# A change to a kernel

A Trainium2 kernel in raw Bass. Each change is traced through the code before it is run; then its result is given, and at the end why.

## The inputs

From the reference program:

~~~python
kernel_name = 'mk_xattn_ffn_d4_seqx_r8_1363f0'
~~~

The reference program's inputs, by name, type and shape:

~~~text
x: float32 [16, 128, 256]
ctx_2048: float32 [16, 128, 256]
mask_1xSxS2_ff0: float32 [1, 128, 128]
mask_BxS2_ff1: float32 [16, 128]
L0_xattn_Wq: float32 [256, 2048]
L0_xattn_bq: float32 [2048]
L0_xattn_Wk: float32 [256, 512]
L0_xattn_bk: float32 [512]
L0_xattn_Wv: float32 [256, 512]
L0_xattn_bv: float32 [512]
L0_xattn_Wo: float32 [2048, 256]
L0_xattn_qn_w: float32 [128]
L0_xattn_kn_w: float32 [128]
L0_ffn_w_gate: float32 [256, 1024]
L0_ffn_w_up: float32 [256, 1024]
L0_ffn_w_down: float32 [1024, 256]
L1_xattn_Wq: float32 [256, 256]
L1_xattn_bq: float32 [256]
L1_xattn_Wk: float32 [256, 256]
L1_xattn_bk: float32 [256]
L1_xattn_Wv: float32 [256, 256]
L1_xattn_bv: float32 [256]
L1_xattn_Wqf: float32 [64, 16]
L1_xattn_Wkf: float32 [64, 16]
L1_xattn_Wo: float32 [256, 256]
L1_xattn_bo: float32 [256]
L1_ffn_wg_router: float32 [32, 256]
L1_ffn_w_gate: float32 [32, 256, 176]
L1_ffn_w_up: float32 [32, 256, 176]
L1_ffn_w_down: float32 [32, 176, 256]
L1_ffn_ws_gate: float32 [256, 352]
L1_ffn_ws_up: float32 [256, 352]
L1_ffn_ws_down: float32 [352, 256]
L2_xattn_wq: float32 [256, 256]
L2_xattn_bq: float32 [256]
L2_xattn_wkv: float32 [512, 256]
L2_xattn_bkv: float32 [512]
L2_xattn_wp: float32 [256, 256]
L2_xattn_bp: float32 [256]
L2_ffn_w_gating: float32 [2, 256, 1024]
L2_ffn_w_linear: float32 [1024, 256]
L3_xattn_Wq: float32 [512, 256]
L3_xattn_Wk: float32 [256, 64]
L3_xattn_Wv: float32 [256, 64]
L3_xattn_Wsk: float32 [256, 64]
L3_xattn_Wsv: float32 [256, 64]
L3_xattn_Wo: float32 [256, 256]
L3_ffn_gate_w: float32 [1024, 256]
L3_ffn_gate_b: float32 [1024]
L3_ffn_val_w: float32 [1024, 256]
L3_ffn_val_b: float32 [1024]
L3_ffn_out_w: float32 [256, 1024]
L3_ffn_out_b: float32 [256]
~~~

## The kernel

This version passes the check below. Parts that the changes do not touch are left out, as marked.

~~~python
import concourse.bass as bass
from concourse import mybir
from contextlib import ExitStack
F32 = mybir.dt.float32
BF16 = mybir.dt.bfloat16
FP8 = mybir.dt.float8e4
I32 = mybir.dt.int32
U32 = mybir.dt.uint32
ALU = mybir.AluOpType
ACT = mybir.ActivationFunctionType
AX = mybir.AxisListType
B, S, H = 16, 128, 256
P = 128
T = B * S
HC = H // P
# ... lines 16 to 36 left out
        self.sem = ctx.enter_context(nc.semaphore(name))
        self.per, self.credit = per, credit
        if isinstance(ctx, Stage):
            ctx.sems.append(self.sem)
    def at(self, t, k=0):
        value = t * self.per + (self.credit + k + 1)
        assert not isinstance(value, int) or value > 0
        return value
def tile_cols(t, width, count=1):
    return bass.ds(t * width, width * count)
def layernorm(nc, mem, name, keep=False, loads=None):
    ctx = Stage(nc)
    with ctx:
        def sb(what, shape, dt=F32):
            return ctx.enter_context(nc.sbuf_tensor(f"{name}_{what}", shape, dt))
        mean, diff, var, rstd, shift = (sb(w, [P, B]) for w in ("mean", "diff", "var", "rstd", "shift"))
        xn = sb("xn", [P, 4, H])
        turned = [ctx.enter_context(nc.psum_tensor(f"{name}_turned{j}", [P, H], F32)) for j in range(4)]
# ... lines 55 to 109 left out
    NH, NKV, D = 16, 4, 128
# ... lines 111 to 114 left out
        def sb(what, shape, dt=F32):
            return ctx.enter_context(nc.sbuf_tensor(f"ga_{what}", shape, dt))
        def bank(what):
            return ctx.enter_context(nc.psum_tensor(f"ga_{what}", [P, 512], F32))
        def signal(what, per=1, credit=0):
            return Signal(ctx, nc, f"ga_{what}", 2 * per, credit)
        w = mem.ga
        xt, ct = sb("xt", [P, 2, HC, P]), sb("ct", [P, 2, HC, P])
        v = sb("v", [P, 2, NKV * D])
        k_tok, k_rms = sb("k_tok", [P, NKV * D]), sb("k_rms", [P, NKV * D])
        kt = sb("kt", [P, 2, NKV, P])
        q_tok = sb("q_tok", [P, 2, G * D])
        qt = sb("qt", [P, 2, G * P])
# ... lines 128 to 130 left out
        score = sb("score", [P, 2, G * P])
# ... lines 132 to 137 left out
        turned, turned_p, mixed, summed = bank("turned"), bank("turned_p"), bank("mixed"), bank("summed")
        scored = [bank(f"scored{j}") for j in range(2)]
# ... lines 140 to 156 left out
        exped = signal("exped", NKV, 2)
# ... lines 158 to 161 left out
        mixed_s = signal("mixed", NKV, 8)
        out_moved = signal("out_moved", NKV, 1)
        summed_s = signal("summed", NKV, 4)
        added = signal("added", 1, 1)
        stat = signal("stat", 1)
        ready = signal("ready")
        LAST = 2 * NKV - 1
        def number(n, last=False):
# ... lines 170 to 225 left out
                def project(t, m, lhs, weight):
                    pe.wait_ge(tok.sem, tok.at(t, m - 2))
                    for c in range(HC):
                        last = pe.matmul(proj[m % 2][:, :], lhs[:, c, :], weight[:, c, :], start=(c == 0), stop=(c == HC - 1))
                    last.then_inc(projected.sem, 1)
# ... lines 231 to 370 left out
                def add(t, b):
                    row = mem.x_tile(t * 2 + b)
                    dve.wait_ge(summed_s.sem, summed_s.at(t, NKV * b + NKV - 1))
                    dve.tensor_tensor(row, row, summed[:, 0:H], ALU.add).then_inc(added.sem, 1)
                    dve.wait_ge(added.sem, added.at(t, b))
                    dve.bn_stats(mem.stats_tile(t * 2 + b), row).then_inc(stat.sem, 1)
# ... lines 377 to 464 left out
    I = 1024
# ... lines 466 to 469 left out
        def sb(what, shape, dt=F32):
            return ctx.enter_context(nc.sbuf_tensor(f"sf_{what}", shape, dt))
        def bank(what):
            return ctx.enter_context(nc.psum_tensor(f"sf_{what}", [P, 512], F32))
        def signal(what, per=1, credit=0):
            return Signal(ctx, nc, f"sf_{what}", per, credit)
# ... lines 476 to 488 left out
        turned = [bank(f"turned{j}") for j in range(2)]
        down = bank("down")
# ... lines 491 to 498 left out
        turn = signal("turn", 2, 2)
        moved = signal("moved", 2, 2)
        downed = signal("downed", 1, 1)
        added = signal("added", 1, 1)
# ... lines 503 to 621 left out
    NH, D, F = 16, 16, 64
    TG = 4
    GT = TG * P
    D1 = D + 1
# ... lines 626 to 628 left out
        def sb(what, shape, dt=F32):
            return ctx.enter_context(nc.sbuf_tensor(f"la_{what}", shape, dt))
        def bank(what):
            return ctx.enter_context(nc.psum_tensor(f"la_{what}", [P, 512], F32))
        def signal(what, per=1, credit=0):
            return Signal(ctx, nc, f"la_{what}", per, credit)
        w = mem.la
        ct = sb("ct", [P, HC, GT])
        qt, kt = sb("qt", [P, HC, GT]), sb("kt", [P, HC, GT])
# ... lines 638 to 641 left out
        own = sb("own", [P, FC, 2, D1])
# ... lines 643 to 648 left out
        value, pair, mix, turned = bank("value"), bank("pair"), bank("mix"), bank("turned")
        NP = 2 * HC + FC
        ready = signal("ready", 4)
# ... lines 652 to 656 left out
        valued = signal("valued", TG, 1)
        v_moved = signal("v_moved", TG, 1)
        paired = signal("paired", TG, 1)
        kv_moved = signal("kv_moved", TG, 1)
        mixed_s = signal("mixed", TG, 1)
        z_step = signal("z_step", 2 * TG)
        normed = signal("normed", TG, 1)
        turn = signal("turn", TG, 1)
        t_moved = signal("t_moved", TG, 1)
        summed = signal("summed", TG, 1)
        biased = signal("biased", TG)
        added = signal("added", TG, 1)
# ... lines 669 to 689 left out
                    def project(n, pairs):
                        pe.wait_ge(moved.sem, moved.at(t, n - 2))
                        for c, (lhs, rhs) in enumerate(pairs):
                            last = pe.matmul(proj[n % 2][:, :], lhs, rhs, start=(c == 0), stop=(c == len(pairs) - 1))
                        last.then_inc(projected.sem, 1)
# ... lines 695 to 835 left out
        def sb(what, shape, dt=F32):
            return ctx.enter_context(nc.sbuf_tensor(f"mr_{what}", shape, dt))
        def bank(what):
            return ctx.enter_context(nc.psum_tensor(f"mr_{what}", [P, 512], F32))
# ... lines 840 to 845 left out
        row = sb("row", [P, 1])
        chosen = sb("chosen", [P, TOPK, B, NE], BF16)
        picks, before = sb("picks", [P, B, NE], BF16), sb("before", [P, B, NE], BF16)
        tri, ones = sb("tri", [P, P], BF16), sb("ones", [P, P], BF16)
        count, tiles, ends, first = (sb(x, [P, NE]) for x in ("count", "tiles", "ends", "first"))
# ... lines 851 to 860 left out
        exped = Signal(ctx, nc, "mr_exped")
        step = Signal(ctx, nc, "mr_step")
        ready = Signal(ctx, nc, "mr_ready")
# ... lines 864 to 968 left out
def moe_dispatch(nc, mem, A):
    RINGS = STAGED
    ctx = Stage(nc)
    with ctx:
        def sb(what, shape, dt=F32):
            return ctx.enter_context(nc.sbuf_tensor(f"md_{what}", shape, dt))
        def bank(what):
            return ctx.enter_context(nc.psum_tensor(f"md_{what}", [P, 512], F32))
        def signal(what, per=1, credit=0):
            return Signal(ctx, nc, f"md_{what}", per, credit)
# ... lines 979 to 990 left out
        turned, down = bank("turned"), bank("down")
        scattered = mem.scattered
        ready = signal("ready")
# ... lines 994 to 998 left out
        turn = signal("turn")
        moved = signal("moved")
        downed = signal("downed")
        added = signal("added")
# ... lines 1003 to 1021 left out
        with nc.Block() as block:
# ... lines 1023 to 1116 left out
            def _(dve):
# ... lines 1118 to 1127 left out
                def add(t):
                    dve.wait_ge(downed.sem, downed.at(t))
                    row = mem.x[:, t, :]
                    dve.tensor_tensor(row, row, down[:, 0:H], ALU.add).then_inc(added.sem, 1)
# ... lines 1132 to 1153 left out
def moe_experts(nc, mem):
    KC = 2
    ctx = Stage(nc)
    with ctx:
        def sb(what, shape, dt=F32):
            return ctx.enter_context(nc.sbuf_tensor(f"me_{what}", shape, dt))
        def bank(what):
            return ctx.enter_context(nc.psum_tensor(f"me_{what}", [P, 512], F32))
        def signal(what, per=1, credit=0):
            return Signal(ctx, nc, f"me_{what}", per, credit)
# ... lines 1164 to 1171 left out
        both = [bank(f"both{j}") for j in range(2)]
        turned_x = [bank(f"turned_x{j}") for j in range(2)]
        down = [bank(f"down{j}") for j in range(2)]
# ... lines 1175 to 1188 left out
        downed = signal("downed", 1, RING)
        y_moved = signal("y_moved", 1, 2)
        LAST = SLOT_TILES - 1
        with nc.Block() as block:
# ... lines 1193 to 1219 left out
            def _(pe):
# ... lines 1221 to 1244 left out
                def go_down(i, j, place):
# ... lines 1246 to 1353 left out
def moe_combine(nc, mem):
    GROUPS = 4
    ctx = Stage(nc)
    with ctx:
        rows = ctx.enter_context(nc.sbuf_tensor("mc_rows", [P, SUMS, B, H], F32))
        read = [Signal(ctx, nc, f"mc_read{g}") for g in range(GROUPS)]
        added = Signal(ctx, nc, "mc_added", per=SUMS)
        stat = Signal(ctx, nc, "mc_stat")
        GT = B // GROUPS
        with nc.Block() as block:
# ... lines 1364 to 1369 left out
            def _(dve):
                for t in range(B):
                    row = mem.x[:, t, :]
# ... lines 1373 to 1378 left out
def quantized_layernorm(nc, mem, name, values, loads=None):
    dt = F32 if values else BF16
    ctx = Stage(nc)
    with ctx:
        def sb(what, shape, dt=F32):
            return ctx.enter_context(nc.sbuf_tensor(f"{name}_{what}", shape, dt))
        mean, diff, var, rstd, shift, top, scale = (sb(w, [P, B]) for w in ("mean", "diff", "var", "rstd", "shift", "top", "scale"))
        xn, shifted, rounded = sb("xn", [P, B, H]), sb("shifted", [P, 4, H]), sb("rounded", [P, 4, H], dt)
        turned = [ctx.enter_context(nc.psum_tensor(f"{name}_turned{j}", [P, H], dt)) for j in range(4)]
# ... lines 1388 to 1391 left out
        topped = Signal(ctx, nc, f"{name}_topped", per=4)
# ... lines 1393 to 1398 left out
        with nc.Block() as block:
# ... lines 1400 to 1408 left out
            def _(dve):
# ... lines 1410 to 1420 left out
                with dve.Fori(0, B // 4) as t:
# ... lines 1422 to 1425 left out
                    for j in range(4):
                        dve.wait_ge(normed.sem, normed.at(t, j))
                        dve.tensor_reduce(top[:, bass.ds(t * 4 + j, 1)], mem.tile(xn, t * 4 + j), AX.X, ALU.max,
                                          apply_absolute_value=True).then_inc(topped.sem, 1)
                dve.wait_ge(topped.sem, B)
                if values:
# ... lines 1432 to 1437 left out
                with dve.Fori(0, B // 4) as t:
# ... lines 1439 to 1442 left out
                    for j in range(4):
# ... lines 1444 to 1446 left out
                        if values:
                            dve.tensor_scalar(rounded[:, j, :], shifted[:, j, :], ROUND, mem.x_step[:, one],
                                              ALU.subtract, ALU.mult).then_inc(xn_ready.sem, 1)
                        else:
                            dve.tensor_scalar(rounded[:, j, :], shifted[:, j, :], ROUND, None, ALU.subtract).then_inc(xn_ready.sem, 1)
                    dve.wait_ge(xn_ready.sem, xn_ready.at(t, 3))
            @block.tensor
            def _(pe):
                pe.sem_inc(turn_done.sem, 4)
                ident = mem.ident if values else mem.ident16
                with pe.Fori(0, B // 4) as t:
                    for j in range(4):
                        pe.wait_ge(xn_ready.sem, xn_ready.at(t, j))
                        pe.wait_ge(moved.sem, moved.at(t, j - 4))
                        for c in range(HC):
                            last = pe.transpose(turned[j][:, c * P:(c + 1) * P], rounded[:, j, c * P:(c + 1) * P], ident[:, :])
                        last.then_inc(turn_done.sem, 1)
            @block.scalar
            def _(act):
                act.sem_inc(moved.sem, 4)
                with act.Fori(0, B // 4) as t:
                    for j in range(4):
                        act.wait_ge(turn_done.sem, turn_done.at(t, j))
                        act.activation(xnt[:, :, bass.ds((t * 4 + j) * P, P)],
                                       turned[j][:, :].rearrange("p (c s) -> p c s", c=HC), ACT.Copy).then_inc(moved.sem, 1)
class QuantizedWeights:
    def __init__(self, nc, ctx, mem, name, pairs, loaded):
        def sb(what, shape, dt=F32):
            return ctx.enter_context(nc.sbuf_tensor(f"{name}_{what}", shape, dt))
        self.pairs, self.ident, self.loaded = pairs, mem.ident, loaded
        self.top, self.step_of, self.per = (sb(w, [P, len(pairs), HC]) for w in ("top", "step_of", "per"))
        self.shifted, self.rounded = sb("shifted", [P, len(pairs), HC, H]), sb("rounded", [P, len(pairs), HC, H])
        self.turned = ctx.enter_context(nc.psum_tensor(f"{name}_turned", [P, 512], F32))
        self.step = Signal(ctx, nc, f"{name}_step")
        self.turn = Signal(ctx, nc, f"{name}_turn")
        self.moved = Signal(ctx, nc, f"{name}_moved")
    def vector(self, dve, i):
# ... lines 1484 to 1497 left out
        for c in range(HC):
            dve.tensor_scalar(self.rounded[:, i, c, :], self.shifted[:, i, c, :], ROUND, step_of[:, i, c:c + 1], ALU.subtract, ALU.mult).then_inc(step.sem, 1)
    def tensor(self, pe, i):
        pe.wait_ge(self.step.sem, 7 * i + 7)
        if i > 0:
            pe.wait_ge(self.moved.sem, i)
        for c in range(HC):
            for r in range(HC):
                block = c * HC + r
                last = pe.transpose(self.turned[:, block * P:(block + 1) * P], self.rounded[:, i, r, c * P:(c + 1) * P], self.ident[:, :])
        last.then_inc(self.turn.sem, 1)
    def scalar(self, act, i):
        _, target = self.pairs[i]
        act.wait_ge(self.turn.sem, i + 1)
        act.activation(target[:, :, :].rearrange("p c n -> p (c n)"), self.turned[:, :], ACT.Copy).then_inc(self.moved.sem, 1)
def quantized_attention(nc, mem):
    NH, D = 16, 16
# ... lines 1515 to 1521 stand in the diff
            return ctx.enter_context(nc.sbuf_tensor(f"qa_{what}", shape, dt))
        def bank(what):
            return ctx.enter_context(nc.psum_tensor(f"qa_{what}", [P, 512], F32))
# ... lines 1525 to 1543 stand in the diff
        qk_moved = signal("qk_moved", 4, 4)
        spread = signal("spread", HC, 2 * HC)
        valued = signal("valued", 1, 2)
# ... lines 1547 to 1594 stand in the diff
                            for c in range(HC):
# ... lines 1596 to 1612 stand in the diff
                    for h in range(UH):
                        last = pe.transpose(turned[k % 2][:, h * P:(h + 1) * P], probs[:, k % 2, h, :], mem.ident[:, :])
                    last.then_inc(turn.sem, 1)
                def mix_up(t, j, k):
                    if k == 0:
                        pe.wait_ge(v_moved.sem, v_moved.at(t, j))
# ... lines 1619 to 1660 stand in the diff
                t = B // 2 - 1
# ... lines 1662 to 1674 stand in the diff
                    act.wait_ge(spread.sem, spread.at(t, HC * (j - 2) + HC - 1))
                    for n, (target, bias) in enumerate(((qt, w.bq), (kt, w.bk))):
                        for m in range(HC):
                            act.activation(target[:, j % 2, m, :], qk[:, (n * HC + m) * P:(n * HC + m + 1) * P], ACT.Identity,
                                           bias=bias[:, m:m + 1]).then_inc(qk_moved.sem, 1)
                def exp(t, j, k):
                    act.wait_ge(lowered.sem, lowered.at(t, j * U + k))
                    act.wait_ge(turn.sem, turn.at(t, j * U + k - 2))
# ... lines 1683 to 1708 stand in the diff
                    batch(t, 1)
# ... lines 1710 to 1724 stand in the diff
                    dve.wait_ge(topped.sem, topped.at(t, n))
                    dve.wait_ge(exped.sem, exped.at(t, n - 2))
                    dve.tensor_tensor(below[:, k % 2, :, :], scored_unit, top[:, k % 2, :].unsqueeze(2).to_broadcast([P, UH, P]),
                                      ALU.subtract).then_inc(lowered.sem, 1)
# ... lines 1729 to 1742 stand in the diff
                    step(2, dve.tensor_reduce(far[:, :], flat, AX.X, ALU.max, apply_absolute_value=True))
                    step(3, dve.tensor_scalar(size[:, :], far[:, :], 1.0 / 127.0, 1e-8, ALU.mult, ALU.max))
                    step(4, dve.reciprocal(per[:, :], size[:, :]))
                    step(5, dve.tensor_scalar(shifted[:, :], flat, per[:, 0:1], ROUND, ALU.mult, ALU.add))
                    dve.wait_ge(turn_o.sem, turn_o.at(t, j - 1))
# ... lines 1748 to 1781 stand in the diff
    WIDTH = 1024
    def __init__(self, nc, ctx, name, pairs, loaded, loads):
        self.pieces = [(a[:, i:i + self.WIDTH], b[:, i:i + self.WIDTH]) for a, b in pairs for i in range(0, a.shape[1], self.WIDTH)]
        self.loaded, self.loads = loaded, loads
        self.small, self.half = (ctx.enter_context(nc.sbuf_tensor(f"{name}_{w}", [P, 2, self.WIDTH], FP8)) for w in ("small", "half"))
        self.over = ctx.enter_context(nc.sbuf_tensor(f"{name}_over", [P, 2, self.WIDTH], BF16))
        self.halved = Signal(ctx, nc, f"{name}_halved")
        self.step = Signal(ctx, nc, f"{name}_step", per=4)
        self.steps = 4 * len(self.pieces)
    def scalar(self, act, i):
        if i == 0:
            act.wait_ge(self.loaded.sem, 16 * self.loads)
        source, _ = self.pieces[i]
        if i >= 2:
            act.wait_ge(self.step.sem, self.step.at(i - 2, 3))
        act.activation(self.half[:, i % 2, :], source, ACT.Copy, scale=0.5, saturate=False).then_inc(self.halved.sem, 1)
    def vector(self, dve, i):
# ... lines 1799 to 1802 left out
        small, half, over = self.small[:, i % 2, :], self.half[:, i % 2, :], self.over[:, i % 2, :]
# ... lines 1804 to 1807 left out
        dve.tensor_scalar(over, half, -E4M3_TOP / 2, None, ALU.min).then_inc(step.sem, 1)
        dve.wait_ge(step.sem, step.at(i, 1))
        dve.scalar_tensor_tensor(over, half, E4M3_TOP / 2, over, ALU.max, ALU.add).then_inc(step.sem, 1)
        dve.wait_ge(step.sem, step.at(i, 2))
        dve.scalar_tensor_tensor(target, over, 2.0, small, ALU.mult, ALU.add).then_inc(step.sem, 1)
def gelu_ffn(nc, mem):
    F = 1024
    FC = F // P
    UC = 2
    U = FC // UC
    TG = 4
    GT = TG * P
    G = B // TG
# ... lines 1821 to 1824 left out
    with ctx:
        def sb(what, shape, dt=BF16):
            return ctx.enter_context(nc.sbuf_tensor(f"gf_{what}", shape, dt))
        def bank(what, banks=1):
            return ctx.enter_context(nc.psum_tensor(f"gf_{what}", [P, banks, 512], F32))
        def signal(what, per=1):
            return Signal(ctx, nc, f"gf_{what}", per)
# ... lines 1832 to 1834 left out
        g = sb("g", [P, DEEP, UC, GT])
        square, cube, part, inner, root, tanh, more, gate, lin, prod, under = (
            sb(x, [P, 2, UC, GT]) for x in ("square", "cube", "part", "inner", "root", "tanh", "more", "gate", "lin", "prod", "under"))
        half = sb("half", [P, 2, UC, GT], FP8)
        small, over = sb("small", [P, 2, FC, GT], FP8), sb("over", [P, 2, FC, GT])
        y = sb("y", [P, TG, H])
        gates, lins = bank("gates", UC), bank("lins", UC)
# ... lines 1842 to 1855 left out
        downed = signal("downed", TG // 2)
        y_moved = signal("y_moved", TG // 2)
        added = signal("added", TG)
        stat = signal("stat", TG)
        with nc.Block() as block:
            @block.tensor
            def _(pe):
# ... lines 1863 to 1882 left out
                def down(q):
# ... lines 1884 to 1955 left out
            def _(dve):
# ... lines 1957 to 2002 left out
                def finish(q):
                    for k in range(TG):
                        row = mem.x[:, q * TG + k, :]
# ... lines 2006 to 2029 left out
QB = 16
NB = S // QB
NG = WH * QB // P
# ... lines 2033 to 2039 left out
def window_projections(nc, mem):
    TG = 4
    GT = TG * P
    NP = 4
    ctx = Stage(nc)
    with ctx:
        def sb(what, shape, dt=F32):
            return ctx.enter_context(nc.sbuf_tensor(f"wp_{what}", shape, dt))
        def bank(what):
            return ctx.enter_context(nc.psum_tensor(f"wp_{what}", [P, 512], F32))
        def signal(what, per=1, credit=0):
            return Signal(ctx, nc, f"wp_{what}", per, credit)
# ... lines 2052 to 2061 left out
        valued = signal("valued", TG, 2)
        v_moved = signal("v_moved", TG, 2)
# ... lines 2064 to 2130 left out
def window_attention(nc, mem):
    U = NB
    LOWS = 4
    LEAD = 2
    UC = NG * P
    ctx = Stage(nc)
    with ctx:
        def sb(what, shape, dt=F32):
            return ctx.enter_context(nc.sbuf_tensor(f"wa_{what}", shape, dt))
        def bank(what):
            return ctx.enter_context(nc.psum_tensor(f"wa_{what}", [P, 512], F32))
        def signal(what, per=1, credit=0):
            return Signal(ctx, nc, f"wa_{what}", 2 * per, credit)
# ... lines 2144 to 2148 left out
        probs, pt = (sb(x, [P, 2, NG, P]) for x in ("probs", "pt"))
        top = sb("top", [P, LOWS, NG])
        HB = NB // 2
        half = sb("half", [P, 2, HB, NG, WD1])
# ... lines 2153 to 2155 left out
        ot = sb("ot", [P, HC, P])
        score = [bank(f"score{j}") for j in range(2)]
        turned = [bank(f"turned{j}") for j in range(2)]
        mix = [bank(f"mix{j}") for j in range(2)]
        turned_o, down = bank("turned_o"), bank("down")
# ... lines 2161 to 2164 left out
        scored = signal("scored", U, 2 * U)
        biased = signal("biased", U, 2)
        topped = signal("topped", U, 2)
        lowered = [signal(f"lowered{j}", U // 2) for j in range(2)]
        exped = signal("exped", U, LOWS)
        turn = signal("turn", U, 2)
        pt_moved = signal("pt_moved", U, 2)
        mixed_s = signal("mixed", U, 2 * U)
        chain = signal("chain", 8, 8)
        placed = [Signal(ctx, nc, f"wa_placed{h}", 32, 16) for h in range(2)]
        token_read = [Signal(ctx, nc, f"wa_token_read{j}", 16) for j in range(2)]
        turn_o = signal("turn_o", 1, 2)
        o_moved = signal("o_moved", 1, 1)
        downed = signal("downed", 1, 1)
        added = signal("added", 1, 1)
# ... lines 2180 to 2194 left out
                def lower(t, j, k):
                    pool.wait_ge(topped.sem, topped.at(t, j * U + k))
                    lower_unit(pool, k).then_inc(lowered[1].sem, 1)
# ... lines 2198 to 2232 left out
                def turn_probs(t, j, k):
                    pe.wait_ge(exped.sem, exped.at(t, j * U + k))
                    pe.wait_ge(pt_moved.sem, pt_moved.at(t, j * U + k - 2))
                    for g in range(NG):
                        last = pe.transpose(turned[k % 2][:, g * P:(g + 1) * P], probs[:, k % 2, g, :], mem.ident[:, :])
                    last.then_inc(turn.sem, 1)
# ... lines 2239 to 2249 left out
                def turn_mixed(t, j):
                    pe.wait_ge(token_read[j % 2].sem, (t + j // 2) * 16 + 16)
                    pe.wait_ge(o_moved.sem, o_moved.at(t, j - 1))
                    for c in range(HC):
                        last = pe.transpose(turned_o[:, c * P:(c + 1) * P], by_token[:, j % 2, c * P:(c + 1) * P], mem.ident[:, :])
                    last.then_inc(turn_o.sem, 1)
                def go_down(t, j):
                    pe.wait_ge(o_moved.sem, o_moved.at(t, j))
                    pe.wait_ge(added.sem, added.at(t, j - 1))
                    for c in range(HC):
                        last = pe.matmul(down[:, 0:H], ot[:, c, :], w.wo[:, c, :], start=(c == 0), stop=(c == HC - 1))
                    last.then_inc(downed.sem, 1)
# ... lines 2262 to 2298 left out
                def exp(t, j, k):
                    act.wait_ge(lowered[k % 2].sem, lowered[k % 2].at(t, (j * U + k) // 2))
                    act.wait_ge(turn.sem, turn.at(t, j * U + k - 2))
                    act.activation(probs[:, k % 2, :, :], low[:, k % LOWS, :, :], ACT.Exp).then_inc(exped.sem, 1)
                def move_probs(t, j, k):
                    act.wait_ge(turn.sem, turn.at(t, j * U + k))
                    act.wait_ge(mixed_s.sem, mixed_s.at(t, j * U + k - 2))
                    act.activation(pt[:, k % 2, :, :].rearrange("p h n -> p (h n)"), turned[k % 2][:, :], ACT.Copy).then_inc(pt_moved.sem, 1)
                def move_mixed(t, j):
                    act.wait_ge(turn_o.sem, turn_o.at(t, j))
                    act.wait_ge(downed.sem, downed.at(t, j - 1))
                    act.activation(ot[:, :, :].rearrange("p c (i q) -> p c i q", q=QB),
                                   turned_o[:, 0:H].rearrange("p (c q i) -> p c i q", c=HC, q=QB), ACT.Copy).then_inc(o_moved.sem, 1)
# ... lines 2312 to 2424 left out
        def sb(what, shape, dt=F32):
            return ctx.enter_context(nc.sbuf_tensor(f"{name}_{what}", shape, dt))
        M = len(matrices)
        self.matrices, self.loaded = matrices, loaded
        self.sums, self.ones = sb("sums", [P, M]), sb("ones", [P, P])
        self.up, self.down = sb("up", [P, M]), sb("down", [P, M])
# ... lines 2431 to 2468 left out
        def sb(what, shape, dt=F32):
            return ctx.enter_context(nc.sbuf_tensor(f"tf_{what}", shape, dt))
        def bank(what, dt=F32):
            return ctx.enter_context(nc.psum_tensor(f"tf_{what}", [P, 2048 // (2 if dt == BF16 else 4)], dt))
        def signal(what, per=1, credit=0):
            return Signal(ctx, nc, f"tf_{what}", per, credit)
# ... lines 2475 to 2479 left out
        rounded = sb("rounded", [P, F], BF16)
# ... lines 2481 to 2484 left out
        turned, down = bank("turned", BF16), bank("down")
        scaled = signal("scaled")
        staged = signal("staged")
        biased = signal("biased")
# ... lines 2489 to 2494 left out
        chain = signal("chain", 6, 12)
        turn = signal("turn", 1, 1)
        moved = signal("moved", 1, 1)
        downed = signal("downed", 1, 1)
        added = signal("added", 1, 1)
# ... lines 2500 to 2639 left out
    def x_tile(self, t):
        return self.tile(self.x, t)
# ... lines 2642 to 2646 left out
        def sb(name, shape, dt=F32):
            return ctx.enter_context(nc.sbuf_tensor(f"moe_{name}", shape, dt))
        mem.xn = sb("xn", [P, B, H])
        mem.slot_to, mem.share = sb("slot_to", [P, B, TOPK], U32), sb("share", [P, B, TOPK])
        mem.fetch, mem.place = (sb(x, [1, SLOT_TILES], I32) for x in ("fetch", "place"))
        mem.moe = w = Memory()
# ... lines 2653 to 2662 left out
        mem.moe_loaded = Signal(ctx, nc, "moe_loaded")
        mem.moe_loads = len(loads)
# ... lines 2665 to 2674 left out
    def sb(name, shape, dt=F32):
        return scope.enter_context(nc.sbuf_tensor(name, shape, dt))
    mem.qa = w = Memory()
    w.wqt, w.wpt = sb("qa_wqt", [P, HC, H]), sb("qa_wpt", [P, HC, H])
    w.wk, w.wv = sb("qa_wk", [P, HC, H]), sb("qa_wv", [P, HC, H])
    w.bq, w.bk = sb("qa_bq", [P, HC]), sb("qa_bk", [P, HC])
    w.bv, w.bp = sb("qa_bv", [P, H]), sb("qa_bp", [P, H])
    mem.gf = w = Memory()
    w.wg, w.wd = sb("gf_wg", [P, 2, HC, 1024], BF16), sb("gf_wd", [P, 8, H], BF16)
    mem.tf = w = Memory()
# ... lines 2685 to 2687 left out
    def sb(name, shape, dt=F32):
        return scope.enter_context(nc.sbuf_tensor(f"wa_{name}", shape, dt))
    mem.wa = w = Memory()
    w.wq, w.wo = sb("wq", [P, 2 * HC, H]), sb("wo", [P, HC, H])
    w.wk, w.wsk, w.wv, w.wsv = sb("wk", [P, HC, P]), sb("wsk", [P, HC, P]), sb("wv", [P, HC, WK * WD]), sb("wsv", [P, HC, WK * WD])
    w.table = sb("table", [P, NB, NG, P])
    w.own = sb("own", [P, NG, P // QB // 2])
# ... lines 2695 to 2701 left out
        def sb(name, shape, dt=F32):
            return ctx.enter_context(nc.sbuf_tensor(f"wa_{name}", shape, dt))
# ... lines 2704 to 2712 left out
        def sb(name, shape, dt=F32):
            return ctx.enter_context(nc.sbuf_tensor(f"tf_{name}", shape, dt))
        w = mem.tf
        mem.xnt16 = sb("xnt16", [P, HC, T], BF16)
        w.bg, w.bv, w.bo = sb("bg", [P, 1024]), sb("bv", [P, 1024]), sb("bo", [P, H])
        mem.tf_loaded = Signal(ctx, nc, "tf_loaded")
        loads = [(w.bg[:, :], A["L3_ffn_gate_b"]), (w.bv[:, :], A["L3_ffn_val_b"]), (w.bo[:, :], A["L3_ffn_out_b"])]
        mem.tf_loads = len(loads)
# ... lines 2721 to 2726 left out
    mem.sf_loads = 3
# ... lines 2728 to 2733 left out
        rows, cols = slice(r * 16, (r + 1) * 16), slice(r * 64, (r + 1) * 64)
# ... lines 2735 to 2737 left out
    mem.la_loads = len(loads)
# ... lines 2739 to 2745 left out
    mem.zero_loads = len(fills)
def program(nc, A, out):
    ctx = ExitStack()
    mem = Memory()
    with ctx:
        def sb(name, shape, dt=F32, scope=ctx):
            return scope.enter_context(nc.sbuf_tensor(name, shape, dt))
        mem.x = sb("x", [P, B, H])
        mem.xnt = sb("xnt", [P, HC, T])
        mem.ctxt = sb("ctxt", [P, HC, T])
        mem.stats = sb("stats", [P, B, 6])
        mem.x_step = sb("x_step", [P, B])
        mem.ident = sb("ident", [P, P])
# ... lines 2759 to 2916 left out
~~~

## The check

Each version is built for the chip and then run in the instruction-level simulator with its race detector on. The run must end, and the outputs must be finite and agree with the reference within bounds. A version can fail by a data race, a semaphore race, a deadlock, NaN or inf, wrong values, a read of memory that it has not written, or a refusal by the build. The simulator fills memory that was never written with NaN and refuses most reads of bytes that still belong to an earlier tile.

## Change 1, to the kernel above

~~~diff
--- before.py
+++ after.py
@@ -1515,7 +1515,8 @@
     D1 = D + 1
     UH = 4
     U = NH // UH
-    UC = U // HC
+    VP = 32
+    SPLIT = P // 2
     ctx = Stage(nc)
     with ctx:
         def sb(what, shape, dt=F32):
@@ -1525,19 +1526,21 @@
         def signal(what, per=1, credit=0):
             return Signal(ctx, nc, f"qa_{what}", 2 * per, credit)
         w = mem.qa
-        own = sb("own", [P, NH // HC, P])
+        own8, own = sb("own8", [P, 2 * UH]), sb("own", [P, UH])
         ct = sb("ct", [P, 2, HC, P])
         qt, kt = sb("qt", [P, 2, HC, P]), sb("kt", [P, 2, HC, P])
-        kd = sb("kd", [P, 2, NH, P])
-        v = sb("v", [P, 2, NH, D1])
+        kd = sb("kd", [P, 2, HC, UH, P])
+        v = sb("v", [P, 2, NH, VP])
         top = sb("top", [P, 2, UH])
-        below, probs, pt = sb("below", [P, 2, UH, P]), sb("probs", [P, 2, UH, P]), sb("pt", [P, 2, UH, P])
+        below, probs, pt = sb("below", [P, 2, UH, P]), sb("probs", [P, 2, UH, P]), sb("pt", [P, U, UH, P])
+        mt = sb("mt", [P, U * P])
         inv, mixed, far, size, per = sb("inv", [P, NH]), sb("mixed", [P, NH, D]), sb("far", [P, 1]), sb("size", [P, 1]), sb("per", [P, 1])
         shifted, rounded = sb("shifted", [P, H]), sb("rounded", [P, H])
         ot = sb("ot", [P, HC, P])
-        score = [bank(f"score{j}") for j in range(2)]
+        score = [bank(f"score{k}") for k in range(U)]
         turned = [bank(f"turned{j}") for j in range(2)]
-        mix, qk, vo, down = bank("mix"), bank("qk"), bank("vo"), bank("down")
+        mix, od = bank("mix"), bank("od")
+        qk = score[0]
         ready = Signal(ctx, nc, "qa_ready")
         staged = signal("staged", 1)
         projected = signal("projected", 1)
@@ -1547,48 +1550,53 @@
         v_moved = signal("v_moved", 1, 1)
         scored = signal("scored", U, 2 * U)
         topped = signal("topped", U, 2)
-        lowered = signal("lowered", U, 2)
+        lowered = signal("lowered", U, U)
         exped = signal("exped", U, 2)
         turn = signal("turn", U, 2)
         pt_moved = signal("pt_moved", U, 2)
         mixed_s = signal("mixed", U, U + 2)
+        mt_moved = signal("mt_moved", 1)
+        backed = signal("backed", 1, 1)
         chain = signal("chain", 7, 7)
         turn_o = signal("turn_o", 1, 1)
-        o_moved = signal("o_moved", 1, 3)
+        o_moved = signal("o_moved", 1)
         downed = signal("downed", 1, 1)
         biased = signal("biased", 1)
-        added = signal("added", 1, 1)
+        added = signal("added", 1, 3)
         stat = signal("stat", 1)
         with nc.Block() as block:
             @block.gpsimd
             def _(pool):
                 pool.memset(v[:, :, :, :], 1.0).then_inc(ready.sem, 1)
-                pool.memset(own[:, :, :], 1.0).then_inc(ready.sem, 1)
+                pool.memset(own8[:, :], 1.0).then_inc(ready.sem, 1)
                 pool.wait_ge(ready.sem, 2)
-                pool.affine_select(out=own[:, :, :], in_=own[:, :, :], compare_op=ALU.is_ge, fill=0.0, base=0,
-                                   pattern=[[-D, NH // HC], [0, P]], channel_multiplier=1).then_inc(ready.sem, 1)
+                pool.affine_select(out=own8[:, :], in_=own8[:, :], compare_op=ALU.is_ge, fill=0.0, base=0,
+                                   pattern=[[-D, 2 * UH]], channel_multiplier=1).then_inc(ready.sem, 1)
                 pool.wait_ge(ready.sem, 3)
-                pool.affine_select(out=own[:, :, :], in_=own[:, :, :], compare_op=ALU.is_ge, fill=0.0, base=D - 1,
-                                   pattern=[[D, NH // HC], [0, P]], channel_multiplier=-1).then_inc(ready.sem, 1)
+                pool.affine_select(out=own8[:, :], in_=own8[:, :], compare_op=ALU.is_ge, fill=0.0, base=D - 1,
+                                   pattern=[[D, 2 * UH]], channel_multiplier=-1).then_inc(ready.sem, 1)
                 pool.wait_ge(ready.sem, 4)
+                pool.tensor_tensor(own[:, :], own8[:, 0:UH], own8[:, UH:2 * UH], ALU.add).then_inc(ready.sem, 1)
+                pool.wait_ge(ready.sem, 5)
                 pool.sem_inc(spread.sem, 2 * HC)
-                n = NH // HC
                 with pool.Fori(0, B // 2) as t:
                     for j in range(2):
                         pool.wait_ge(valued.sem, valued.at(t, j - 2))
                         pool.tensor_copy(ct[:, j, :, :], mem.ctxt[:, :, bass.ds((t * 2 + j) * P, P)]).then_inc(staged.sem, 1)
-                        pool.wait_ge(qk_moved.sem, qk_moved.at(t, 4 * j + 3))
+                        row = mem.x_tile(t * 2 + j)
+                        pool.tensor_tensor(row, row, w.bp[:, :], ALU.add).then_inc(biased.sem, 1)
                         pool.wait_ge(scored.sem, scored.at(t, (j - 2) * U + U - 1))
                         for c in range(HC):
-                            pool.tensor_tensor(kd[:, j, c * n:(c + 1) * n, :], kt[:, j, c, :].unsqueeze(1).to_broadcast([P, n, P]),
-                                               own[:, :, :], ALU.mult).then_inc(spread.sem, 1)
+                            pool.wait_ge(qk_moved.sem, qk_moved.at(t, 4 * j + HC + c))
+                            pool.tensor_tensor(kd[:, j, c, :, :], kt[:, j, c, :].unsqueeze(1).to_broadcast([P, UH, P]),
+                                               own[:, :].unsqueeze(2).to_broadcast([P, UH, P]), ALU.mult).then_inc(spread.sem, 1)
             @block.tensor
             def _(pe):
-                for s, n in ((valued, 2), (scored, 2 * U), (turn, 2), (mixed_s, U + 2), (turn_o, 1), (downed, 1)):
-                    pe.sem_inc(s.sem, n)
-                pe.wait_ge(ready.sem, 4)
+                for s in (valued, scored, turn, mixed_s, backed, turn_o, downed):
+                    pe.sem_inc(s.sem, s.credit)
                 def project(t, j):
                     pe.wait_ge(qk_moved.sem, qk_moved.at(t, 4 * j - 1))
+                    pe.wait_ge(lowered.sem, lowered.at(t, (j - 1) * U))
                     cols = bass.ds((t * 2 + j) * P, P)
                     for n, (weight, source) in enumerate(((w.wqt, mem.xnt), (w.wk, mem.ctxt))):
                         for m in range(HC):
@@ -1596,17 +1604,19 @@
                                 last = pe.matmul(qk[:, (n * HC + m) * P:(n * HC + m + 1) * P], weight[:, c, m * P:(m + 1) * P], source[:, c, cols],
                                                  start=(c == 0), stop=(c == HC - 1))
                     last.then_inc(projected.sem, 1)
+                def values(t, j):
                     pe.wait_ge(staged.sem, staged.at(t, j))
-                    pe.wait_ge(o_moved.sem, o_moved.at(t, j - 3))
+                    pe.wait_ge(added.sem, added.at(t, j - 3))
                     for c in range(HC):
-                        last = pe.matmul(vo[:, 0:H], ct[:, j % 2, c, :], w.wv[:, c, :], start=(c == 0), stop=(c == HC - 1))
+                        last = pe.matmul(od[:, H:2 * H], ct[:, j % 2, c, :], w.wv[:, c, :], start=(c == 0), stop=(c == HC - 1))
                     last.then_inc(valued.sem, 1)
-                def scores(t, j, k):
-                    if k == 0:
-                        pe.wait_ge(spread.sem, spread.at(t, HC * j + HC - 1))
-                    pe.wait_ge(lowered.sem, lowered.at(t, j * U + k - 2))
-                    pe.matmul(score[k % 2][:, :], qt[:, j % 2, k // UC, :], kd[:, j % 2, k * UH:(k + 1) * UH, :],
-                              start=True, stop=True).then_inc(scored.sem, 1)
+                def scores(t, j, c):
+                    pe.wait_ge(spread.sem, spread.at(t, HC * j + c))
+                    pe.wait_ge(lowered.sem, lowered.at(t, (j - 1) * U + 2 * c + 1))
+                    for half in range(2):
+                        rows = slice(half * SPLIT, (half + 1) * SPLIT)
+                        pe.matmul(score[2 * c + half][:, :], qt[rows, j % 2, c, :], kd[rows, j % 2, c, :, :],
+                                  start=True, stop=True).then_inc(scored.sem, 1)
                 def turn_probs(t, j, k):
                     pe.wait_ge(exped.sem, exped.at(t, j * U + k))
                     pe.wait_ge(pt_moved.sem, pt_moved.at(t, j * U + k - 2))
@@ -1619,42 +1629,56 @@
                         pe.wait_ge(chain.sem, chain.at(t, 7 * (j - 1) + 1))
                     pe.wait_ge(pt_moved.sem, pt_moved.at(t, j * U + k))
                     for h in range(UH):
-                        g = k * UH + h
-                        last = pe.matmul(mix[:, g * D1:(g + 1) * D1], pt[:, k % 2, h, :], v[:, j % 2, g, :], start=True, stop=True)
+                        last = pe.matmul(mix[32 * h:32 * h + 32, k * P:(k + 1) * P], v[:, j % 2, k * UH + h, :], pt[:, k, h, :], start=True, stop=True)
                     last.then_inc(mixed_s.sem, 1)
-                def turn_mixed(t, j, ahead=2):
+                def turn_back(t, j):
+                    pe.wait_ge(mt_moved.sem, mt_moved.at(t, j))
+                    for k in range(U):
+                        last = pe.transpose(mix[:, k * P:(k + 1) * P], mt[:, k * P:(k + 1) * P], mem.ident[:, :])
+                    last.then_inc(backed.sem, 1)
+                def turn_mixed(t, j, final=False):
                     pe.wait_ge(chain.sem, chain.at(t, 7 * j + 6))
-                    pe.wait_ge(v_moved.sem, v_moved.at(t, j + ahead))
+                    if final:
+                        pe.wait_ge(added.sem, added.at(t, j - 1))
+                    else:
+                        pe.wait_ge(v_moved.sem, v_moved.at(t, j + 2))
                     for c in range(HC):
-                        last = pe.transpose(vo[:, H + c * P:H + (c + 1) * P], rounded[:, c * P:(c + 1) * P], mem.ident[:, :])
+                        last = pe.transpose(od[:, c * P:(c + 1) * P], rounded[:, c * P:(c + 1) * P], mem.ident[:, :])
                     last.then_inc(turn_o.sem, 1)
                 def go_down(t, j):
                     pe.wait_ge(o_moved.sem, o_moved.at(t, j))
-                    pe.wait_ge(added.sem, added.at(t, j - 1))
                     for c in range(HC):
-                        last = pe.matmul(down[:, 0:H], ot[:, c, :], w.wpt[:, c, :], start=(c == 0), stop=(c == HC - 1))
+                        last = pe.matmul(od[:, 0:H], ot[:, c, :], w.wpt[:, c, :], start=(c == 0), stop=(c == HC - 1))
                     last.then_inc(downed.sem, 1)
-                def batch(t, j, first=False, final=False):
-                    for k in range(U):
-                        if k < U - 1:
-                            scores(t, j, k + 1)
-                        elif not final:
-                            scores(t, j + 1, 0)
-                        turn_probs(t, j, k)
-                        if k > 0:
-                            mix_up(t, j, k - 1)
-                        elif not first:
-                            mix_up(t, j - 1, U - 1)
-                        if k == 0 and not final:
-                            project(t, j + 1)
-                        if k == 2 and not first:
-                            turn_mixed(t, j - 1, 1 if final else 2)
-                        if k == 3 and not first:
-                            go_down(t, j - 1)
+                def batch(t, j, before=2, final=False):
+                    turn_probs(t, j, 0)
+                    if before >= 1:
+                        mix_up(t, j - 1, U - 1)
+                    if before >= 2:
+                        go_down(t, j - 2)
+                    if not final:
+                        project(t, j + 1)
+                    turn_probs(t, j, 1)
+                    if before >= 1:
+                        turn_back(t, j - 1)
+                    if not final:
+                        scores(t, j + 1, 0)
+                        values(t, j + 1)
+                    turn_probs(t, j, 2)
+                    mix_up(t, j, 0)
+                    mix_up(t, j, 1)
+                    turn_probs(t, j, 3)
+                    mix_up(t, j, 2)
+                    if before >= 1:
+                        turn_mixed(t, j - 1, final)
+                    if not final:
+                        scores(t, j + 1, 1)
                 project(0, 0)
+                values(0, 0)
                 scores(0, 0, 0)
-                batch(0, 0, first=True)
-                batch(0, 1)
+                scores(0, 0, 1)
+                batch(0, 0, before=0)
+                batch(0, 1, before=1)
                 with pe.Fori(1, B // 2 - 1) as t:
                     batch(t, 0)
                     batch(t, 1)
@@ -1662,13 +1686,14 @@
                 batch(t, 0)
                 batch(t, 1, final=True)
                 mix_up(t, 1, U - 1)
-                pe.wait_ge(o_moved.sem, o_moved.at(t, 0))
-                turn_mixed(t, 1, 0)
+                go_down(t, 0)
+                turn_back(t, 1)
+                turn_mixed(t, 1, final=True)
                 go_down(t, 1)
             @block.scalar
             def _(act):
-                for s, n in ((qk_moved, 4), (exped, 2), (pt_moved, 2), (o_moved, 3)):
-                    act.sem_inc(s.sem, n)
+                for s in (qk_moved, exped, pt_moved):
+                    act.sem_inc(s.sem, s.credit)
                 def move_qk(t, j):
                     act.wait_ge(projected.sem, projected.at(t, j))
                     act.wait_ge(scored.sem, scored.at(t, (j - 2) * U + U - 1))
@@ -1683,26 +1708,35 @@
                     act.activation(probs[:, k % 2, :, :], below[:, k % 2, :, :], ACT.Exp, scale=D ** -0.5).then_inc(exped.sem, 1)
                 def move_probs(t, j, k):
                     act.wait_ge(turn.sem, turn.at(t, j * U + k))
-                    act.wait_ge(mixed_s.sem, mixed_s.at(t, j * U + k - 2))
-                    act.activation(pt[:, k % 2, :, :].rearrange("p h n -> p (h n)"), turned[k % 2][:, :], ACT.Copy).then_inc(pt_moved.sem, 1)
+                    act.wait_ge(mixed_s.sem, mixed_s.at(t, (j - 1) * U + k))
+                    act.activation(pt[:, k, :, :].rearrange("p h n -> p (h n)"), turned[k % 2][:, :], ACT.Copy).then_inc(pt_moved.sem, 1)
+                def move_mix(t, j):
+                    act.wait_ge(mixed_s.sem, mixed_s.at(t, j * U + U - 1))
+                    act.wait_ge(backed.sem, backed.at(t, j - 1))
+                    act.activation(mt[:, :], mix[:, :], ACT.Copy).then_inc(mt_moved.sem, 1)
                 def move_mixed(t, j):
                     act.wait_ge(turn_o.sem, turn_o.at(t, j))
                     act.wait_ge(downed.sem, downed.at(t, j - 1))
-                    act.activation(ot[:, :, :].rearrange("p c n -> p (c n)"), vo[:, H:2 * H], ACT.Copy).then_inc(o_moved.sem, 1)
-                def batch(t, j, first=False, final=False):
-                    for k in range(U):
-                        move_probs(t, j, k)
-                        if k < U - 1:
-                            exp(t, j, k + 1)
-                        elif not final:
-                            exp(t, j + 1, 0)
-                        if k == 0 and not final:
-                            move_qk(t, j + 1)
-                        if k == 2 and not first:
-                            move_mixed(t, j - 1)
+                    act.activation(ot[:, :, :].rearrange("p c n -> p (c n)"), od[:, 0:H], ACT.Copy).then_inc(o_moved.sem, 1)
+                def batch(t, j, before=True, final=False):
+                    move_probs(t, j, 0)
+                    if before:
+                        move_mix(t, j - 1)
+                    exp(t, j, 1)
+                    if not final:
+                        move_qk(t, j + 1)
+                    move_probs(t, j, 1)
+                    exp(t, j, 2)
+                    move_probs(t, j, 2)
+                    exp(t, j, 3)
+                    move_probs(t, j, 3)
+                    if not final:
+                        exp(t, j + 1, 0)
+                    if before:
+                        move_mixed(t, j - 1)
                 move_qk(0, 0)
                 exp(0, 0, 0)
-                batch(0, 0, first=True)
+                batch(0, 0, before=False)
                 batch(0, 1)
                 with act.Fori(1, B // 2 - 1) as t:
                     batch(t, 0)
@@ -1710,15 +1744,16 @@
                 t = B // 2 - 1
                 batch(t, 0)
                 batch(t, 1, final=True)
+                move_mix(t, 1)
                 move_mixed(t, 1)
             @block.vector
             def _(dve):
-                for s, n in ((topped, 2), (lowered, 2), (v_moved, 1), (chain, 7), (added, 1)):
-                    dve.sem_inc(s.sem, n)
-                dve.wait_ge(ready.sem, 4)
+                for s in (topped, lowered, v_moved, chain, added):
+                    dve.sem_inc(s.sem, s.credit)
+                dve.wait_ge(ready.sem, 1)
                 def lower(t, j, k):
                     n = j * U + k
-                    scored_unit = score[k % 2][:, :].rearrange("p (h n) -> p h n", h=UH)
+                    scored_unit = score[k][:, :].rearrange("p (h n) -> p h n", h=UH)
                     dve.wait_ge(scored.sem, scored.at(t, n))
                     dve.wait_ge(lowered.sem, lowered.at(t, n - 2))
                     dve.tensor_reduce(top[:, k % 2, :], scored_unit, AX.X, ALU.max).then_inc(topped.sem, 1)
@@ -1729,14 +1764,14 @@
                 def move_value(t, j):
                     dve.wait_ge(valued.sem, valued.at(t, j))
                     dve.wait_ge(mixed_s.sem, mixed_s.at(t, (j - 2) * U + U - 1))
-                    dve.tensor_tensor(v[:, j % 2, :, 0:D], vo[:, 0:H].rearrange("p (h d) -> p h d", h=NH),
+                    dve.tensor_tensor(v[:, j % 2, :, 0:D], od[:, H:2 * H].rearrange("p (h d) -> p h d", h=NH),
                                       w.bv[:, :].rearrange("p (h d) -> p h d", h=NH), ALU.add).then_inc(v_moved.sem, 1)
                 def round_mixed(t, j):
-                    sums = mix[:, 0:NH * D1].rearrange("p (h d) -> p h d", h=NH)
+                    sums = mix[:, :].rearrange("p (h d) -> p h d", h=NH)
                     def step(k, ins):
                         ins.then_inc(chain.sem, 1)
                         dve.wait_ge(chain.sem, chain.at(t, 7 * j + k))
-                    dve.wait_ge(mixed_s.sem, mixed_s.at(t, j * U + U - 1))
+                    dve.wait_ge(backed.sem, backed.at(t, j))
                     step(0, dve.reciprocal(inv[:, :], sums[:, :, D]))
                     step(1, dve.tensor_tensor(mixed[:, :, :], sums[:, :, 0:D], inv[:, :].unsqueeze(2).to_broadcast([P, NH, D]), ALU.mult))
                     flat = mixed[:, :, :].rearrange("p h d -> p (h d)")
@@ -1748,34 +1783,33 @@
                     step(6, dve.tensor_scalar(rounded[:, :], shifted[:, :], ROUND, size[:, 0:1], ALU.subtract, ALU.mult))
                 def add(t, j):
                     row = mem.x_tile(t * 2 + j)
-                    dve.tensor_tensor(row, row, w.bp[:, :], ALU.add).then_inc(biased.sem, 1)
                     dve.wait_ge(biased.sem, biased.at(t, j))
                     dve.wait_ge(downed.sem, downed.at(t, j))
-                    dve.tensor_tensor(row, row, down[:, 0:H], ALU.add).then_inc(added.sem, 1)
+                    dve.tensor_tensor(row, row, od[:, 0:H], ALU.add).then_inc(added.sem, 1)
                     dve.wait_ge(added.sem, added.at(t, j))
                     dve.bn_stats(mem.stats_tile(t * 2 + j), row).then_inc(stat.sem, 1)
-                def batch(t, j, first=False, final=False):
-                    for k in range(U):
-                        if k < U - 1:
-                            lower(t, j, k + 1)
-                        elif not final:
-                            lower(t, j + 1, 0)
-                        if k == 0 and not first:
-                            round_mixed(t, j - 1)
-                        if k == 1 and not final:
-                            move_value(t, j + 1)
-                        if k == 3 and not first:
-                            add(t, j - 1)
+                def batch(t, j, before=2, final=False):
+                    lower(t, j, 1)
+                    if before >= 2:
+                        add(t, j - 2)
+                    lower(t, j, 2)
+                    if before >= 1:
+                        round_mixed(t, j - 1)
+                    lower(t, j, 3)
+                    if not final:
+                        move_value(t, j + 1)
+                        lower(t, j + 1, 0)
                 move_value(0, 0)
                 lower(0, 0, 0)
-                batch(0, 0, first=True)
-                batch(0, 1)
+                batch(0, 0, before=0)
+                batch(0, 1, before=1)
                 with dve.Fori(1, B // 2 - 1) as t:
                     batch(t, 0)
                     batch(t, 1)
                 t = B // 2 - 1
                 batch(t, 0)
                 batch(t, 1, final=True)
+                add(t, 0)
                 round_mixed(t, 1)
                 add(t, 1)
 class Float8Weights:
~~~

### Trace

1. Hunks, all in `quantized_attention` (NH=16, D=16, D1=17, UH=4, U=4, HC=2; `signal` doubles `per`). Below, b = 2t+j is the batch.
- 1515: `UC` goes; `VP=32`, `SPLIT=64`.
- 1525: `own8` [P,8], `own` [P,4], `kd` [P,2,2,4,P], `v` [P,2,16,32], `pt` 4 slots, new `mt`; banks `score0..3`, `turned0..1`, `mix`, `od`; `qk` aliases `score[0]`.
- 1547: credits `lowered` 4, `o_moved` 0, `added` 3; new `mt_moved`, `backed`; mask rebuilt; bias add moves to pool; the tensor engine loses `ready>=4`.
- 1596: `values` split off into `od[:, H:2H]`; `scores` become two 64-row matmuls.
- 1619: `mix_up` transposed into partition slices; `turn_back` new; `turn_mixed` and `go_down` use `od[:, 0:H]`; new `batch`.
- 1662: tensor tail; scalar credits.
- 1683: `move_probs` waits; `move_mix` new; scalar `batch`.
- 1710, 1729, 1748: vector `ready>=1`, `score[k]`, `od`, `backed`, new `batch` and tail.

2. Space. PSUM holds 4+2+1+1 = 8 banks, as before. SBUF per partition: `kd` 16384→8192, `own` 4096→48, `v` 2176→4096, `pt` 4096→8192, `mt` +2048. The net is −4176 bytes.

3. Credits. Each `sem_inc` now uses `s.credit`, so each wait names event index t·per+k. Events per t: `scored` 8, `lowered` 8, `mixed` 8, `spread` 4, `backed`, `mt_moved`, `biased`, `added` 2. Lowest values: `added.at(0,-3)`=1, `lowered.at(0,-4)`=1, `backed.at(0,-1)`=1, `mixed.at(0,-5)`=2. All are positive, and the credits meet them. Each semaphore has one incrementing engine.

4. Values of the scores. `own8[p,i]`=1 where 16i ≤ p ≤ 16i+15. `own[p,h]` = own8[p,h]+own8[p,4+h]. Rows 64·half..64·half+63 of chunk c give head 8c+4·half+h = 4k+h with k=2c+half, which matches `v[:, j%2, k*UH+h, :]`. Both operands start at partition 0 or 64, as the Trainium skill "TensorE: Matmul & The Clock Gate" requires for the row tile. The two row tiles write different banks, `score[2c]` and `score[2c+1]`. Pool waits `ready>=5` before it reads `own`.

5. Values of the mix. `mix[32h:32h+32, kP:(k+1)P]` = v(keys×32)ᵀ·pt(keys×queries), at partitions 0/32/64/96, each matmul a single group, so clearing bits loses nothing. The memset covers all 32 columns of `v` with 1.0, so row 16 is the denominator and no unwritten byte is read. After `turn_back`, column 128k+32h+d holds head 4k+h, and `sums` with h=16 gives d=32. `sums[:, :, D]` and `0:D` are right. `pe.wait_ge(ready...)` is gone; does `mix_up` still follow the memset? It waits `v_moved`, and the vector engine waits `ready>=1` first, which only the memset or the later-issued `own8` memset raise. Both are full-partition pool instructions, each core doing the `v` memset first, so the passing order holds.

6. Score banks. `project(b)` writes `score0` after `qk_moved` 4b−1 and `lowered` 4(b−1), the last read of `score0`. `scores(b,0)` waits `spread` 2b, which follows `qk_moved` 4b+2 only: the copy of k chunk 0. The copy with index 4b+3 reads `qk[:, 384:512]`, in `score0`.
Suspicion: can `scores(b,0)`, half 0, write `score[0][:, :]` while `move_qk`'s fourth activation still reads it? Its waits are `spread.at(t, HC*j + c)` with c=0 and `lowered.at(t, (j-1)*U + 1)`. Pool's c=0 product waits `qk_moved.at(t, 4*j + HC + 0)`, index 4b+2.

7. First trip. Tensor order: `project(0,0)`, `values(0,0)`, `scores(0,0,0)`.
- `project` waits `qk_moved>=4` and `lowered>=1`, both credits.
- `values` waits `staged>=1` (pool's first copy) and `added>=1` (credit).
- `scores(0,0,0)` waits `spread>=5`, raised after `qk_moved>=7`, that is credit 4 plus three activations, and `lowered>=2`, a credit.

The fourth activation raises `qk_moved` to 8; nothing before this matmul waits for 8. The matmul writes all 512 columns of `score0`, including 384:512, which that activation reads to fill `kt[:, 0, 1, :]`. The old pool wait `qk_moved.at(t, 4*j+3)` before both products is removed, and the old `qk` was a bank of its own. The Trainium skill "PSUM — Partial Sum Buffer" states that two engines on one bank and quadrant collide. The read and the write are unordered: a data race, on the first batch.

8. Later trips. In `batch(b)`, `scores(b+1,0)` follows `turn_probs(b,1)` and `turn_back(b−1)`.
- `turn_probs(b,1)` waits `exped` 4b+1 and `pt_moved` 4b−1.
- `turn_back` waits `mt_moved` b−1.
- On the scalar queue `move_mix(b−1)` and `exp(b,1)` both precede `move_qk(b+1)`.
- `lowered` 4b+1 follows `exped` 4b−1, also earlier.

The same hole recurs for b=1, a middle b such as 8, and b=15. `scores(b,1)` waits `spread` 2b+1, after `qk_moved` 4b+3, but it comes too late and writes banks 2 and 3.

9. Progress up to the race. `move_qk(0,0)` needs `projected>=1` and the `scored` credit; pool needs `valued>=1` and `scored.at(0,-5)`=4, both credits. Nothing blocks before step 7's matmul.

10. Bank `od`, briefly. `values(b+1)` waits `added` b−2, after `go_down(b−2)` and `move_mixed(b−2)`. `turn_mixed(b−1)` waits `v_moved` b+1, which the vector engine issues after `add(b−2)`, whose `added` wait it has passed. `go_down` waits `o_moved`. In the tail `final` waits `added` j−1; for `turn_mixed(7,0,final)` that is `added` 13, issued in the vector `batch(7,1)` after `move_value(15)`. These close.

11. Bank `mix` and `pt`. `mix_up(b,0)` waits `chain` 7(b−1)+1, the last read of `sums`. `move_mix(b)` waits `mixed` 4b+3 and `backed` b−1; `turn_back(b)` waits `mt_moved` b; `round_mixed(b)` waits `backed` b. `move_probs(b,k)` waits `mixed` 4(b−1)+k, the last reader of slot k. Each pair is ordered by a named wait.

12. Bias on pool. `row += w.bp` touches row b, and `add` waits `biased` b before its own write. Pool's lead is bounded by `valued` b−2. The load of `w.bp` and the stage boundary are in lines left out. Operands are SBUF only, legal for GpSimd.

13. Cycles. `values(b+1)` needs `add(b−2)`, which needs `go_down(b−2)`, earlier in the same tensor batch, and `lower(b,1)`, which needs `exped` 4b−1. `turn_mixed(b−1)` needs `move_value(b+1)`, behind `lower(b,3)`, which needs `exped` 4b+1. All come earlier in their queues; no cycle appears.

14. Weighing. Shapes, banks and arithmetic hold, and no deadlock was found. The missing order between `move_qk`'s fourth activation and `scores(0,0,0)` on `score0` holds on every schedule and is met in the first batch. Wrong `kt` values would only follow from it. The forecast is a data race reported on that bank.

Verdict before the run: it fails with a data race (chance of passing: 4 in 100).

### Result

The version failed with a data race.

~~~text
PsumBankConflict: PSUM bank conflict (core 0): PE WRITE(qa_score0) and the earlier Activation READ(qa_score0) both use PSUM bank 0, partitions 0-31, and nothing orders them: the earlier instruction is Activation instruction #1470 and engine PE is only synchronized with Activation instructions through #1469.
Prior Instruction I-9942 : ACT Activation out=[dt.float32@qa_kt_set+128:[[512, 128], [1, 128]]] in=[dt.float32@qa_score0_set+384:[[512, 128], [1, 128]], dt.float32@qa_bk_set+1:[[2, 128], [1, 1]], 1, 0] func=ActivationFunctionType.Identity  update:S[qa_qk_moved]++1
Current Instruction I-9372 :  PE Matmult wait:S[qa_lowered]>=2 out=[dt.float32@qa_score0_set:[[512, 128], [1, 512]]] in=[dt.float32@qa_kd_set:[[2048, 64], [1, 512]], dt.float32@qa_qt_set:[[512, 64], [1, 128]]] start_tensor_calc=True stop_tensor_calc=True tile_size=(64, 128) tile_position=(0, 0)  update:S[qa_scored]++1
~~~

## Trying a fix

Steps 6 and 7 found this fault. Activation #1470, `I-9942`, is their fourth `move_qk` copy, reading `qa_score0` from column 384; PE matmul `I-9372`, with `qa_lowered` at 2, is half 0 of `scores(0, 0, 0)`, synchronized only through #1469, the third copy.

~~~diff
--- before.py
+++ after.py
@@ -1612,4 +1612,5 @@
                     last.then_inc(valued.sem, 1)
                 def scores(t, j, c):
+                    pe.wait_ge(qk_moved.sem, qk_moved.at(t, 4 * j + 3))
                     pe.wait_ge(spread.sem, spread.at(t, HC * j + c))
                     pe.wait_ge(lowered.sem, lowered.at(t, (j - 1) * U + 2 * c + 1))
~~~

The tensor engine now waits for index 4b+3, the fourth copy, before `score0` is overwritten, on every batch; pool keeps its split waits. The copy needs only `projected` and older `scored` and `spread` events, and directly follows the third copy, already required, so no cycle arises. No space or count changes. The remaining risk is a second fault in `od`, `mix` or the new 64-row and 32-column tiles that the first race hid. Chance of passing: 85 in 100.

The patched version passed the check.

The run confirms that the missing wait was the whole fault that the check could see; the patched version was not run on a chip. The wait cures it. For `c == 1` it orders nothing new, since that `spread` event already follows the same copy. The overlap of the fourth copy with half 0 that it removes was the race itself, and half 1 is queued behind half 0. Raising pool's c=0 wait would also serve, at the cost of its split.

## Why change 1 failed

The deciding rule is in the Trainium skill "PSUM — Partial Sum Buffer": two engines on one bank and quadrant need a semaphore between them, even where their columns differ.

Before the change `qk` had its own bank, and pool waited `qk_moved.at(t, 4 * j + 3)` before both products.

A chip is exposed too (not run): by that page an overlap raises `PSUM_COLLISION` and the colliding read mostly gets wrong data, and a late read would take scores as keys.

The trace in hindsight. Steps 6 and 7 decided it, and they hold.

One clause of step 3 is false as written: not every `sem_inc` uses `s.credit`, since pool keeps `pool.sem_inc(spread.sem, 2 * HC)`. That equals the credit of `spread`, 4, so the counts stand.

Step 12 rested on left-out lines for the load of `w.bp` and the stage boundary. Step 5 inferred that `ready>=1` implies that the `v` memset has finished, from each Q7 core taking it first.

The patched version differs only by the added wait, so the simulator accepts those places, the `od`, `mix` and `pt` orders of steps 10 and 11, and the absence of a cycle in step 13. That settles nothing about the chip.

To carry over. When a change gives one PSUM bank two roles, whether or not it also splits a wait into finer ones, follow the wait chain of the new role's first write back to a semaphore count. Check that the count reaches the last access of the old role to that bank by another engine, not only the read that feeds the write's operand.
